# A change to a kernel

A Trainium2 kernel in raw Bass. Each change is traced through the code before it is run; then its result is given, and at the end why.

## The inputs

The reference program's inputs, by name, type and shape:

~~~text
L0_attn_x: float32 [1, 2048, 256]
L0_attn_Wq: float32 [256, 256]
L0_attn_Wk: float32 [256, 256]
L0_attn_Wv: float32 [256, 256]
L0_attn_Wo: float32 [256, 256]
L0_attn_rms_w: float32 [256]
L0_ffn_weight: float32 [256, 256]
L0_ffn_bias: float32 [256]
L1_attn_Wq: float32 [256, 256]
L1_attn_Wk: float32 [256, 16]
L1_attn_Wv: float32 [256, 16]
L1_attn_Wo: float32 [256, 256]
L1_attn_bo: float32 [256]
L1_ffn_SU_ug: float32 [256]
L1_ffn_SU_dp: float32 [1024]
L1_ffn_Wscale_ug: float32 [2048]
L1_ffn_Wscale_dp: float32 [256]
L1_ffn_W_up: float32 [1024, 256]
L1_ffn_W_gate: float32 [1024, 256]
L1_ffn_W_down: float32 [256, 1024]
L2_attn_Wu: float32 [256, 256]
L2_attn_bu: float32 [256]
L2_attn_Wv: float32 [256, 256]
L2_attn_bv: float32 [256]
L2_attn_Wg1: float32 [64, 256]
L2_attn_bg1: float32 [64]
L2_attn_Wg2: float32 [256, 64]
L2_attn_bg2: float32 [256]
L2_attn_conv_w: float32 [256, 1, 3]
L2_attn_conv_b: float32 [256]
L2_ffn_W_fc: float32 [1024, 256]
L2_ffn_W_proj: float32 [256, 1024]
L3_attn_wq_comp: float32 [256, 64]
L3_attn_wq_up: float32 [64, 2048]
L3_attn_wk: float32 [256, 128]
L3_attn_wv: float32 [256, 128]
L3_attn_q_norm_w: float32 [128]
L3_attn_k_norm_w: float32 [128]
L3_attn_sink_logit: float32 [16]
L3_attn_out_w1: float32 [4, 512, 256]
L3_attn_out_w2: float32 [1024, 256]
L3_ffn_gate_w: int32 [1024, 256]
L3_ffn_gate_scale: float32 [1024]
L3_ffn_up_w: int32 [1024, 256]
L3_ffn_up_scale: float32 [1024]
L3_ffn_down_w: int32 [256, 1024]
L3_ffn_down_scale: float32 [256]
~~~

## The kernel

This version passes the check below. Parts that the changes do not touch are left out, as marked.

~~~python
import math
from contextlib import ExitStack
import numpy as np
import concourse.bass as bass
from concourse import mybir
F32 = mybir.dt.float32
BF16 = mybir.dt.bfloat16
I32 = mybir.dt.int32
ALU = mybir.AluOpType
ACT = mybir.ActivationFunctionType
AX = mybir.AxisListType
P = 128
T = 2048
E = 256
KT = E // P
NT = T // P
CH = 512
NC = T // CH
TPC = CH // P
H = 16
D0 = E // H
# ... lines 22 to 28 left out
F_BANK, T_BANK = 4, 6
# ... lines 30 to 48 left out
def constants():
# ... lines 50 to 53 left out
    freq = (f(1.0 / 1024.0) ** np.linspace(0.0, 1.0, D0 // 4, dtype=f)).astype(f)
    freq = np.concatenate([freq, np.zeros(D0 // 4, f)])
# ... lines 56 to 58 left out
    c["rope0"] = np.ascontiguousarray(rope.reshape(2, NT, P, D0).transpose(2, 0, 1, 3))
# ... lines 60 to 66 left out
    heads = (np.arange(E) // D0).reshape(KT, P).T
    c["qdecay"] = (r[heads][:, :, None] ** (i[None, None, :] + 1.0)).astype(f)
    c["chunkdecay"] = (r[heads] ** float(P)).astype(f)
    c["parity"] = (i[:, None] // D0 % 2 == np.arange(2)[None, :]).astype(f)
    c["pairdiag"] = (i[:, None] // D0 % 2 == np.arange(32)[None, :] // D0).astype(f)
# ... lines 72 to 83 left out
    c["denrow"] = (i[:, None] == 32 * np.arange(4)[None, :] + D0).astype(f)
# ... lines 85 to 92 left out
def setup(nc, ctx):
# ... lines 94 to 118 left out
    def view(off, shape, dt=F32):
# ... lines 120 to 127 left out
        if len(shape) > 2:
            names = "abcdef"[:len(shape) - 1]
            ap = ap.rearrange(f"p ({' '.join(names)}) -> p {' '.join(names)}", **dict(zip(names, shape[1:])))
# ... lines 131 to 164 left out
        last = dve.bn_stats(k.stats[:, j, :], R[:, j, :])
    st.link(last)
    for j in range(TPC):
        last = dve.bn_aggr(k.mv[:, j, :], k.stats[:, j, :])
# ... lines 169 to 175 left out
        last = dve.tensor_scalar(X[:, j, :], R[:, j, :], k.mv[:, j, 0:1], k.rstd[:, j:j + 1],
                                 ALU.subtract, ALU.mult)
# ... lines 178 to 183 left out
RD0 = D0 // 4
# ... lines 185 to 188 left out
def l0_alloc(k):
# ... lines 190 to 212 left out
    a.wo = take([P, KT, E])
    a.rope = take([P, 2, NT, D0])
# ... lines 215 to 238 left out
def l0_sp(k, sp, I):
# ... lines 240 to 247 left out
    for dst, src in [(a.wv, w("L0_attn_Wv")), (a.rope, I["rope0"]), (k.ident[:, :], I["ident"]), (a.kdecay, I["kdecay"]),
                     (a.parity, I["parity"]), (a.qdecay, I["qdecay"])]:
        sp.dma_start(dst, src).then_inc(a.ld1, 16)
    for dst, src in [(a.dmask, I["dmask"]), (a.cdecay, I["chunkdecay"]), (a.pair, I["pairdiag"])]:
        sp.dma_start(dst, src).then_inc(a.ld2, 16)
    for c in range(1, NC):
        turned_x(c)
    for dst, src in [(a.wo, w("L0_attn_Wo")), (a.rmsw, I["L0_attn_rms_w"])]:
        sp.dma_start(dst, src).then_inc(a.ldx, 16)
# ... lines 257 to 259 left out
def l0_pe(k, pe):
# ... lines 261 to 287 left out
    def scores(t):
# ... lines 289 to 291 left out
        for kt in range(KT):
            for g in range(4):
                r = slice(32 * g, 32 * g + 32)
# ... lines 295 to 297 left out
    def out(t):
# ... lines 299 to 305 left out
        for kt in range(KT):
            for g in range(4):
                r = slice(32 * g, 32 * g + 32)
# ... lines 309 to 316 left out
    def keys_values(t):
        pe.wait_ge(a.v_ev, min(t + 4, NT))
        pe.wait_ge(a.kd, t + 1)
        pieces = a.VM[:, t % RING0, :, :, :].rearrange("p g u (w d) -> p g (u w) d", d=D0)
# ... lines 321 to 347 left out
def l0_act(k, act, st):
    a, PS = k.l0, k.PS
    h4 = lambda ap: ap.rearrange("p (h d) -> p h d", d=D0 // 2)
# ... lines 351 to 356 left out
    def values(t):
# ... lines 358 to 360 left out
        v4 = PS[:, V0, 0:E].rearrange("p (g u d) -> p g u d", u=2, d=D0)
        act.activation(a.VM[:, t % RING0, :, 0, 0:D0], v4[:, :, 0, :], ACT.Copy)
        act.activation(a.VM[:, t % RING0, :, 1, D0:2 * D0], v4[:, :, 1, :], ACT.Copy).then_inc(a.v_ev, 1)
# ... lines 364 to 391 left out
def l0_pool(k, pool, st):
# ... lines 393 to 399 left out
    for n in range(NT + 3):
        t = n
        if t < NT:
            x = a.QK[:, t % 2, :].rearrange("p (h d) -> p h d", d=D0 // 2)[:, :, 0:RD0]
# ... lines 404 to 408 left out
            pool.tensor_tensor(a.KD[:, t % RING0, :].rearrange("p (h d) -> p h d", h=H),
                               a.QK[:, t % 2, E:2 * E].rearrange("p (h d) -> p h d", h=H),
                               bc(a.kdecay, 2, D0), ALU.mult).then_inc(a.kd, 1)
# ... lines 412 to 421 left out
def l0_dve(k, dve, st):
    a, PS = k.l0, k.PS
    def decay_scores(t):
# ... lines 425 to 429 left out
        for half in range(2):
            g = slice(2 * half, 2 * half + 2)
# ... lines 432 to 434 left out
    def rotate(t):
        dve.wait_ge(a.cp, t + 1)
        x = PS[:, QK0, :].rearrange("p (h u d) -> p h u d", u=2, d=D0 // 2)
        q = a.QK[:, t % 2, :].rearrange("p (h u d) -> p h u d", u=2, d=D0 // 2)
        cos, sin = a.rope[:, 0, t, 0:RD0], a.rope[:, 1, t, :]
        dve.tensor_tensor(a.T1[:, t % 2, :, :], PS[:, QK0, :].rearrange("p (h d) -> p h d", d=D0 // 2)[:, :, 0:RD0],
                          bc(cos, 1, 4 * H), ALU.mult)
        dve.tensor_tensor(q[:, :, 0, 0:RD0], x[:, :, 1, 0:RD0], bc(sin[:, 0:RD0], 1, 2 * H), ALU.mult)
        dve.tensor_tensor(q[:, :, 1, 0:RD0], x[:, :, 0, 0:RD0], bc(sin[:, D0 // 2:D0 // 2 + RD0], 1, 2 * H),
# ... lines 444 to 459 left out
    def mean_squares(c):
        dve.wait_ge(a.ssq, TPC * (c + 1))
        dve.wait_ge(a.kvmm, min(TPC * (c + 1) + 1, NT))
        tiles = slice(TPC * c, TPC * (c + 1))
# ... lines 464 to 467 left out
    for n in range(NT + 3):
# ... lines 469 to 480 left out
        if n == 10:
            dve.wait_ge(a.ldx, 16 * 6)
            for kt in range(KT):
                last = dve.tensor_scalar(a.wo[:, kt, :], a.wo[:, kt, :], a.rmsw[:, kt:kt + 1], None, ALU.mult)
# ... lines 485 to 495 left out
def l0_out(k, pe, n):
# ... lines 497 to 507 left out
    for j in range(TPC):
        t = TPC * c + j
        for kt in range(KT):
            last = pe.matmul(f_tile(k, j, 2 * (n % 2)), a.O[:, t, kt, :], a.wo[:, kt, :], start=kt == 0, stop=kt == KT - 1)
# ... lines 512 to 519 left out
def f_tile(k, j, bank=F_BANK):
    return k.PS[:, bank + j // 2, E * (j % 2):E * (j % 2) + E]
# ... lines 522 to 546 left out
        last = pe.matmul(k.PS[:, QK0, 0:E], k.ones[:, :], a.abs[:, kt, :], start=kt == 0, stop=kt == KT - 1)
# ... lines 548 to 562 left out
def l0f_out(k, pe, n):
# ... lines 564 to 569 left out
    for j in range(TPC):
        t = TPC * c + j
        F = f_tile(k, j, 2 * (n % 2))
# ... lines 573 to 648 left out
PARTS = 6
SROWS = PARTS * D0
MROWS = 3
QK1 = E + P
QKV1 = QK1 + D0
SPLIT_DMAS = 12
G1 = 4
NI1 = NC * (H // G1)
AHEAD1 = 7
F1_BANK = 0
T1_BANK = 2
ROWS_OF_HIGH, ROWS_OF_MID, ROWS_OF_LOW = (0, 3, 5), (1, 4), (2,)
class Plan1:
    def __init__(self):
        self.first = [0]
        self.blocks = []
        self.units = []
        self.last_unit = []
        for i in range(NI1):
            c, g = i // 4, i % 4
            for j in range(TPC * (c + 1)):
                self.blocks.append((i, j, P * max(0, j - TPC * c)))
            self.first.append(len(self.blocks))
            for t in range(TPC):
                n = P * (t + 1)
                for h in range(0, G1, 2):
                    if c == 0:
                        self.units.append((i, t, h, 2, 0, 1, n))
                    if c == 1:
                        self.units += [(i, t, h, 1, 0, 2, n), (i, t, h + 1, 1, 0, 2, n)]
                    if c == 2:
                        self.units += [(i, t, h, 1, 0, 2, CH), (i, t, h + 1, 1, 0, 2, CH), (i, t, h, 2, 2, 1, n)]
                    if c == 3:
                        self.units += [(i, t, h, 1, 0, 2, CH), (i, t, h, 1, 2, 2, n),
                                       (i, t, h + 1, 1, 0, 2, CH), (i, t, h + 1, 1, 2, 2, n)]
            self.last_unit.append(len(self.units) - 1)
        self.nb = len(self.blocks)
        self.steps = range(-AHEAD1, self.nb + 4)
        self.units_at, self.mt_at, self.den_at, self.rdt_at, self.out_at, self.turn_at, self.sum_at = {}, {}, {}, {}, {}, {}, {}
        done = 0
        for n in self.steps:
            upto = self.units_by(n)
            self.units_at[n] = range(done, upto)
            done = upto
        for i in range(NI1):
            self.mt_at[self.first[i] - 4] = i
            if i < NI1 - 2:
                self.den_at[self.first[i + 1] + 1] = i
            self.rdt_at[self.first[i + 1] + 3] = i
        self.den_at[self.nb] = NI1 - 2
        self.den_at[self.nb + 1] = NI1 - 1
        self.rdt_at[self.nb + 2] = self.rdt_at.pop(self.first[NI1 - 1] + 3)
        for c in range(NC - 1):
            s = self.nb - 20 + 5 * c
            for j in range(TPC):
                self.out_at[s + j] = (c, j)
            self.sum_at[s + TPC] = c
            self.turn_at[s + TPC + 4] = c
        self.unit_ring, self.den_ring, self.mt_ring, self.rdt_ring = {}, {}, {}, {}
        a = 0
        for n in self.steps:
            if n in self.mt_at:
                self.mt_ring[self.mt_at[n]] = a
                a += 1
            for u in self.units_at[n]:
                self.unit_ring[u] = a
                a += 1
            for ring, at in ((self.den_ring, self.den_at), (self.rdt_ring, self.rdt_at)):
                if n in at:
                    ring[at[n]] = a
                    a += 1
    def units_by(self, n):
        for i in range(NI1):
            end = self.first[i] - AHEAD1
            if n <= end:
                if i == 0:
                    return self.last_unit[0] + 1
                begin = self.first[i - 1] - AHEAD1
                size = self.last_unit[i] - self.last_unit[i - 1]
                return self.last_unit[i - 1] + 1 + size * (n - begin) // (end - begin)
# ... lines 729 to 734 stand in the diff
HADAMARD_AT1 = {P1.first[NI1 - 1] + 4: 0, P1.first[NI1 - 1] + 7: 1}
FOLD_FROM1 = P1.first[NI1 - 1] + 2
BIAS1_AT = {P1.first[8 + c] + 5: c for c in range(NC)}
def l1_alloc(k):
    k.l1 = a = Names()
    v = k.view
    o = 0
    def take(shape, dt=F32):
        nonlocal o
        n = 1
        for s in shape[1:]:
            n *= s
        ap = v(o, shape, dt)
        o += n * (4 if dt == F32 else 2) // 4
        return ap
    a.QS = take([P, H, T], BF16)
    a.KS = take([P, T], BF16)
    a.VX = take([P, NT, 32])
    a.AN = take([P, H // 4, T])
    probabilities = o
    a.PB = take([P, 3, 4, CH])
    normed = probabilities - H // 4 * T
    part = 3 * CH // 2
    homes = [probabilities, probabilities + 3 * part, normed, normed + 3 * part]
    a.hb, a.mb, a.lb = ([v(at + part * i, [P, 3, CH], BF16) for at in homes] for i in range(3))
    a.r1 = v(normed + 6 * part, [P, 3, CH])
    a.OT = take([P, 2, CH])
    a.w = take([P, KT, QKV1])
    a.wo = take([P, H // 4, E])
    a.bias = take([P, E])
    a.mq = take([P, P])
    a.mk = take([P, P])
    a.mqb = take([P, P], BF16)
    a.mkb = take([P, P], BF16)
    a.denrow = take([P, G1])
    a.krow = take([P, 4])
    a.kpart = take([P, 2, CH], BF16)
    a.NM = take([P, 2, TPC, G1])
    a.MA = take([P, 2, 2, TPC, G1])
    a.Mr = take([P, TPC, G1])
    a.Mp = take([P, 2, TPC, MROWS, G1], BF16)
    a.MT = take([P, 2, CH], BF16)
    a.RT = take([P, 2, TPC, G1])
# ... lines 778 to 783 stand in the diff
    a.stack = [s("l1_even_parts_stacked"), s("l1_odd_parts_stacked")]
    a.s1, a.m1, a.nm, a.mp = s("l1_maxima_scores"), s("l1_maxima_bank_drained"), s("l1_maxima"), s("l1_maxima_parts")
    a.mrow = s("l1_maxima_rows")
    a.s2, a.e2, a.pv, a.ot = s("l1_scores"), s("l1_scores_bank_drained"), s("l1_values"), s("l1_values_evacuated")
    a.rx, a.an, a.biased = s("l1_sum_inverse_spread"), s("l1_heads_normed"), s("l1_x_biased")
L1_LOADS = 16 * 8
def l1_sp(k, sp, I):
    a = k.l1
    w = lambda n: I[n].rearrange("(t p) e -> p t e", p=P)
    for dst, src in [(a.w[:, :, 0:E], w("L1_attn_Wq")), (a.w[:, :, E:QK1], w("L1_attn_Wk")),
                     (a.w[:, :, QK1:QKV1], w("L1_attn_Wv")), (a.bias, I["L1_attn_bo"].partition_broadcast(P)),
                     (a.mq, I["mask_q"]), (a.mk, I["mask_k"]), (a.denrow, I["denrow"]), (a.krow, I["krow"])]:
        sp.dma_start(dst, src).then_inc(a.ld, 16)
    def stack(c, part, rows):
        for p in rows:
            for m in range(KT):
                sp.dma_start(a.QS[p:SROWS:PARTS, HP * m:HP * (m + 1), CH * c:CH * (c + 1)],
                             part[c][:, m, :]).then_inc(a.stack[c % 2], 16)
    def stack_chunk(c):
        sp.wait_ge(a.ev, HIGHS1[c][0])
        if c >= 2:
            sp.wait_ge(a.stack[c % 2], 16 * SPLIT_DMAS)
        stack(c, a.hb, ROWS_OF_HIGH)
        sp.wait_ge(a.mid, c + 1)
        stack(c, a.mb, ROWS_OF_MID)
        sp.wait_ge(a.low, 2 * c + 1)
        stack(c, a.lb, ROWS_OF_LOW)
    def maxima_rows(i):
        c, g = i // 4, i % 4
        sp.wait_ge(a.m1, P1.mt_ring[i] + 1)
        if i >= 1:
            sp.wait_ge(a.mrow, 16 * i)
        sp.dma_start(a.QS[SROWS:SROWS + MROWS, G1 * g:G1 * (g + 1), CH * c:CH * (c + 1)],
                     a.MT[0:MROWS * G1, i % 2, :]).then_inc(a.mrow, 16)
# ... lines 818 to 832 stand in the diff
    if (c, half) == (0, 0):
        pe.wait_ge(a.ld, L1_LOADS)
        pe.wait_ge(k.l0.sq, NT)
    if (c, half) == (0, 1):
        pe.wait_ge(a.res, 1)
    if (c, half) == (1, 0):
        pe.wait_ge(a.res, 2)
        pe.wait_ge(a.ev, VALUES1[0])
    if (c, half) == (1, 1):
        pe.wait_ge(a.res, 3)
    if c == 2:
        pe.wait_ge(k.r_done, len(EARLY))
    if c == 3:
        pe.wait_ge(a.res, RES1[1])
        pe.wait_ge(a.ev, VALUES1[1])
    first = 6 if c < 2 else 4 * (c - 2)
    for m in ([(0, 1), (2,)][half] if c < 2 else range(3)):
        b = first + (m - 2 * half if c < 2 else m)
        for kt in range(KT):
            last = pe.matmul(PS[:, b, :], a.w[:, kt, P * m:P * (m + 1)], k.XT[:, kt, CH * c:CH * (c + 1)],
                             start=kt == 0, stop=kt == KT - 1)
    last.then_inc(a.prj, 1)
    if c < 2 and half == 0:
        return
    for j in range(TPC):
        t = TPC * c + j
        for kt in range(KT):
            last = pe.matmul(PS[:, first + (1 if c < 2 else 3), D0 * t:D0 * (t + 1)], k.XT[:, kt, P * t:P * (t + 1)],
                             a.w[:, kt, QK1:], start=kt == 0, stop=kt == KT - 1)
    last.then_inc(a.prj, 1)
def l1_high(k, act, c, half):
    a, PS = k.l1, k.PS
    act.wait_ge(a.prj, HIGHS1[c][half])
    first = 6 if c < 2 else 4 * (c - 2)
    part, banks = (slice(0, 2), 2) if c < 2 and half == 0 else (slice(2, 3), 1) if c < 2 else (slice(0, 3), 3)
    act.activation(a.hb[c][:, part, :], PS[:, first:first + banks, :], ACT.Copy).then_inc(a.ev, 1)
    if c < 2 and half == 0:
        return
    act.wait_ge(a.prj, VALUES1[c])
    act.activation(a.VX[:, TPC * c:TPC * (c + 1), 0:D0],
                   PS[:, first + (1 if c < 2 else 3), TPC * D0 * c:TPC * D0 * (c + 1)].rearrange("p (j d) -> p j d", d=D0),
                   ACT.Copy).then_inc(a.ev, 1)
def l1_middle(k, act, c):
    a = k.l1
    act.wait_ge(a.res, RES1[c])
    act.activation(a.mb[c], a.r1, ACT.Copy).then_inc(a.mid, 1)
def l1_residual(k, dve, c, half):
    a, PS = k.l1, k.PS
    dve.wait_ge(a.ev, HIGHS1[c][half])
    if c >= 1 and half == 0:
        dve.wait_ge(a.mid, c)
        dve.wait_ge(a.low, 2 * c - 1)
    first = 6 if c < 2 else 4 * (c - 2)
    part, banks = (slice(0, 2), 2) if c < 2 and half == 0 else (slice(2, 3), 1) if c < 2 else (slice(0, 3), 3)
    dve.tensor_tensor(a.r1[:, part, :], PS[:, first:first + banks, :], a.hb[c][:, part, :], ALU.subtract).then_inc(a.res, 1)
def l1_low(k, dve, c):
    a = k.l1
    dve.wait_ge(a.mid, c + 1)
    dve.wait_ge(a.res, RES1[c])
    dve.tensor_tensor(a.lb[c], a.r1, a.mb[c], ALU.subtract).then_inc(a.low, 1)
def l1_keys(k, dve, st, c):
    a = k.l1
    if c >= 1:
        dve.wait_ge(a.low, 2 * c)
    st.link(dve.tensor_scalar(a.kpart[:, 0, :], a.hb[c][:, 2, :], a.krow[:, 0:1], a.krow[:, 1:2], ALU.mult, ALU.add))
    st.link(dve.scalar_tensor_tensor(a.kpart[:, 1, :], a.mb[c][:, 2, :], a.krow[:, 2:3], a.kpart[:, 0, :],
                                     ALU.mult, ALU.add))
    dve.wait_ge(a.low, 2 * c + 1)
    dve.scalar_tensor_tensor(a.KS[:, CH * c:CH * (c + 1)], a.lb[c][:, 2, :], a.krow[:, 3:4], a.kpart[:, 1, :],
                             ALU.mult, ALU.add).then_inc(a.low, 1)
def l1_set(k, pool, st):
    a = k.l1
    pool.memset(a.VX[:, :, D0:D0 + 1], 1.0)
    st.link(pool.memset(a.VX[:, :, D0 + 1:32], 0.0))
    pool.memset(a.wo, 0.0).then_inc(a.z, 1)
    pool.wait_ge(a.ld, L1_LOADS)
    pool.tensor_copy(a.mqb, a.mq).then_inc(a.z, 1)
    pool.tensor_copy(a.mkb, a.mk).then_inc(a.z, 1)
def l1_pe(k, pe):
    a, PS = k.l1, k.PS
    PSb = PS[:, :, :].bitcast(BF16)
    flat = PS[:, :, :].rearrange("p b n -> p (b n)")
    pe.wait_ge(a.res, RES1[2])
    pe.wait_ge(a.ev, VALUES1[2])
    pe.wait_ge(a.z, 3)
    def unit(u):
        i, t, h0, nh, kc0, nkc, n = P1.units[u]
        c, g = i // 4, i % 4
        x = P1.unit_ring[u]
        if u == 0 or P1.units[u - 1][0] // 4 != c:
            pe.wait_ge(a.stack[c % 2], 16 * SPLIT_DMAS * (c // 2 + 1))
            pe.wait_ge(a.low, 2 * c + 2)
        if x >= 2:
            pe.wait_ge(a.m1, x - 1)
        for e in range(nh):
            q = a.QS[0:SROWS, G1 * g + h0 + e, CH * c + P * t:CH * c + P * (t + 1)]
            for b in range(nkc):
                kc = kc0 + b
                o = 2 * CH * (x % 2) + CH * (nkc * e + b)
                w = n if kc == c else CH
                last = pe.matmul(flat[:, o:o + w], q, a.KS[0:SROWS, CH * kc:CH * kc + w], start=True, stop=kc < c)
            if kc == c:
                last = pe.matmul(flat[:, o + n - P:o + n], k.identb[:, :], a.mqb, start=False, stop=True)
        last.then_inc(a.s1, 1)
    def free_pair(x):
        if x >= 2:
            pe.wait_ge(a.m1, x - 1)
        return 2 * (x % 2)
    def turn_maxima(i):
        b = free_pair(P1.mt_ring[i])
        pe.wait_ge(a.mp, i + 1)
        for t in range(TPC):
            last = pe.transpose(PSb[0:MROWS * G1, b, P * t:P * (t + 1)],
                                a.Mp[:, i % 2, t, :, :].rearrange("p a h -> p (a h)"), k.identb[:, :])
        last.then_inc(a.s1, 1)
    def score(n, r):
        i, j, lo = P1.blocks[n]
        c, g = i // 4, i % 4
        x = G1 * n + r
        if n == P1.first[i] and r == 0:
            pe.wait_ge(a.mrow, 16 * (i + 1))
        if x >= 3:
            pe.wait_ge(a.e2, x - 2)
        b = 4 + x % 3
        rows = SROWS + MROWS
        last = pe.matmul(PS[:, b, lo:CH], a.KS[0:rows, P * j:P * (j + 1)], a.QS[0:rows, G1 * g + r, CH * c + lo:CH * (c + 1)],
                         start=True, stop=j < TPC * c)
        if j >= TPC * c:
            last = pe.matmul(PS[:, b, lo:lo + P], k.identb[:, :], a.mkb, start=False, stop=True)
        last.then_inc(a.s2, 1)
    def value(n):
        i, j, lo = P1.blocks[n]
        c = i // 4
        if j == 0 and i >= 1:
            pe.wait_ge(a.ot, i)
        pe.wait_ge(a.e2, G1 * (n + 1))
        for r in range(G1):
            last = pe.matmul(PS[32 * r:32 * r + 32, 7, lo:CH], a.VX[:, j, :], a.PB[:, n % 3, r, lo:CH],
                             start=j == 0, stop=j == TPC * (c + 1) - 1)
        last.then_inc(a.pv, 1)
    def sums(i):
        pe.wait_ge(a.ot, i + 1)
        if i >= NI1 - 2:
            b = T1_BANK + i - (NI1 - 2)
            pe.wait_ge(k.xt_done, 3 * NC - 1)
        else:
            b = free_pair(P1.den_ring[i])
        for t in range(TPC):
            last = pe.matmul(PS[:, b, G1 * t:G1 * (t + 1)], a.OT[:, i % 2, P * t:P * (t + 1)], a.denrow, start=True, stop=True)
        last.then_inc(a.s1, 1)
    def turn_inverse(i):
        if i >= NI1 - 2:
            b = 4 + i - (NI1 - 2)
            pe.wait_ge(a.e2, G1 * P1.nb)
        else:
            b = free_pair(P1.rdt_ring[i])
        pe.wait_ge(a.rx, i + 1)
        for t in range(TPC):
            last = pe.transpose(PS[:, b, P * t:P * (t + 1)], a.RX[:, i % 2, t, :, :].rearrange("p r d -> p (r d)"),
                                k.ident[:, :])
        last.then_inc(a.s1, 1)
    def out(c, j):
# ... lines 995 to 1006 stand in the diff
        units = list(P1.units_at[n])
        half = (len(units) + 1) // 2
        scored = 0 <= n + 1 < P1.nb
        if n in P1.mt_at:
            if n < 0:
                pe.wait_ge(a.res, RES1[LAST1])
                pe.wait_ge(a.ev, VALUES1[LAST1])
            turn_maxima(P1.mt_at[n])
        if scored:
            score(n + 1, 0)
        for u in units[:half]:
            unit(u)
        if scored:
            score(n + 1, 1)
        if 0 <= n < P1.nb:
            value(n)
        if scored:
            score(n + 1, 2)
        for u in units[half:]:
            unit(u)
        if scored:
            score(n + 1, 3)
        if n in P1.den_at:
            sums(P1.den_at[n])
        if n in P1.rdt_at:
            turn_inverse(P1.rdt_at[n])
        if n in P1.out_at:
            out(*P1.out_at[n])
        if n in P1.turn_at:
            tail_pe(k, pe, NC * 3 + P1.turn_at[n], P1.turn_at[n], T1_BANK)
    for j in range(TPC):
        out(NC - 1, j)
    hadamard_pe(k, pe)
    tail_pe(k, pe, NC * 4 - 1, NC - 1)
def l1_act(k, act, st):
    a, PS = k.l1, k.PS
    def exps(n):
        i, j, lo = P1.blocks[n]
        if n == 0:
            for par in range(2):
                act.wait_ge(a.stack[par], 16 * SPLIT_DMAS)
        if n >= 3:
            act.wait_ge(a.pv, n - 2)
        for r in range(G1):
            x = G1 * n + r
            act.wait_ge(a.s2, x + 1)
            act.activation(a.PB[:, n % 3, r, lo:CH], PS[:, 4 + x % 3, lo:CH], ACT.Exp, scale=D0 ** -0.5).then_inc(a.e2, 1)
    def values_out(i):
        act.wait_ge(a.pv, P1.first[i + 1])
        if i >= 2:
            act.wait_ge(a.m1, P1.rdt_ring[i - 2] + 1)
        act.activation(a.OT[:, i % 2, :], PS[:, 7, :], ACT.Copy).then_inc(a.ot, 1)
    for n in P1.steps:
        if 0 <= n + 1 < P1.nb:
            exps(n + 1)
        if n + 1 in P1.first[1:]:
            values_out(P1.first.index(n + 1) - 1)
        if n in P1.turn_at:
            tail_act(k, act, 3 * NC + P1.turn_at[n], P1.turn_at[n], T1_BANK)
    tail_act(k, act, 4 * NC - 1, NC - 1)
def l1_pool(k, pool, st):
    a = k.l1
    def add_bias(c):
        pool.wait_ge(k.tr_done, AT0[1, c] + 1)
        X = k.X[:, TPC * c:TPC * (c + 1), :]
        pool.tensor_tensor(X, X, bc(a.bias, 1, TPC), ALU.add).then_inc(a.biased, 1)
    def parts(i):
        if i // 4 < 2:
            pool.wait_ge(a.m1, P1.unit_ring[P1.last_unit[i]] + 1)
        else:
            pool.wait_ge(a.nm, i - 7)
        if i >= 2:
            pool.wait_ge(a.s1, P1.mt_ring[i - 2] + 1)
        nm = a.NM[:, i % 2, :, :]
        part = lambda p: a.Mp[:, i % 2, :, p, :]
        st.link(pool.tensor_copy(part(0), nm))
        st.link(pool.tensor_tensor(a.Mr, nm, part(0), ALU.subtract))
        st.link(pool.tensor_copy(part(1), a.Mr))
        pool.tensor_tensor(part(2), a.Mr, part(1), ALU.subtract).then_inc(a.mp, 1)
    def spread(i):
        pool.wait_ge(a.m1, P1.den_ring[i] + 1)
        if i >= 2:
            pool.wait_ge(a.s1, P1.rdt_ring[i - 2] + 1)
        pool.tensor_copy(a.RX[:, i % 2, :, :, :], bc(a.RT[:, i % 2, :, :], 3, 32)).then_inc(a.rx, 1)
    for n in P1.steps:
        if n in P1.mt_at:
            parts(P1.mt_at[n])
# ... lines 1094 to 1102 left out
def l1_dve(k, dve, st):
# ... lines 1104 to 1106 left out
    def unit(u):
# ... lines 1108 to 1114 left out
        dst = a.NM[:, i % 2, t, h0:h0 + nh] if c < 2 else a.MA[:, i % 2, kc0 // 2, t, h0:h0 + nh]
        if nh == 2:
            src = flat[:, o:o + 2 * CH].rearrange("p (h n) -> p h n", h=2)[:, :, 0:n]
        else:
            src = flat[:, o:o + CH * (nkc - 1) + n]
        dve.tensor_reduce(dst, src, AX.X, ALU.max, negate=True).then_inc(a.m1, 1)
    def combine(i):
        dve.wait_ge(a.m1, P1.unit_ring[P1.last_unit[i]] + 1)
        dve.tensor_tensor(a.NM[:, i % 2, :, :], a.MA[:, i % 2, 0, :, :], a.MA[:, i % 2, 1, :, :], ALU.min).then_inc(a.nm, 1)
    def inverse(i):
        x = P1.den_ring[i]
        dve.wait_ge(a.s1, x + 1)
        b = 2 * (x % 2) if i < NI1 - 2 else T1_BANK + i - (NI1 - 2)
        if i >= 2:
            dve.wait_ge(a.rx, i - 1)
        dve.reciprocal(a.RT[:, i % 2, :, :], PS[:, b, 0:TPC * G1].rearrange("p (t r) -> p t r", t=TPC)).then_inc(a.m1, 1)
    def maxima_rows(i):
        x = P1.mt_ring[i]
        dve.wait_ge(a.s1, x + 1)
        if i >= 2:
            dve.wait_ge(a.mrow, 16 * (i - 1))
        dve.tensor_copy(a.MT[0:MROWS * G1, i % 2, :], PSb[0:MROWS * G1, 2 * (x % 2), 0:CH]).then_inc(a.m1, 1)
    def normed(i):
        c, g = i // 4, i % 4
        x = P1.rdt_ring[i]
        b = 2 * (x % 2) if i < NI1 - 2 else 4 + i - (NI1 - 2)
# ... lines 1141 to 1145 left out
        dve.tensor_tensor(a.AN[:, g, CH * c:CH * (c + 1)], a.OT[:, i % 2, :], PS[:, b, :], ALU.mult).then_inc(a.m1, 1)
    for n in P1.steps:
        if n in P1.mt_at:
            maxima_rows(P1.mt_at[n])
# ... lines 1150 to 1159 left out
        if n in P1.rdt_at:
            normed(P1.rdt_at[n])
        if n in HADAMARD_AT1:
            hadamard_sums(k, dve, st, HADAMARD_AT1[n])
        if n in P1.sum_at:
            c = P1.sum_at[n]
            dve.wait_ge(a.biased, c + 1)
            tail_dve(k, dve, st, 2 * NC + c, c, bank=F1_BANK)
    dve.wait_ge(a.biased, NC)
    tail_sum(k, dve, 3 * NC - 1, NC - 1, bank=F1_BANK)
# ... lines 1170 to 1190 left out
        last = pe.matmul(PS[:, n % 2, :], a.gate[:, kt, P * it:P * (it + 1)], k.XT[:, kt, CH * c:CH * (c + 1)],
                         start=kt == 0, stop=kt == KT - 1)
# ... lines 1193 to 1196 left out
        last = pe.matmul(PS[:, 2 + n % 2, :], a.up[:, kt, P * it:P * (it + 1)], k.XT[:, kt, CH * c:CH * (c + 1)],
                         start=kt == 0, stop=kt == KT - 1)
    last.then_inc(a.u_mm, 1)
def glu_pe(k, pe, a, s, between=None, early=0, front=None):
    def up(c, first=0):
        for it in range(first, HT):
# ... lines 1203 to 1206 left out
    for c in range(NC):
# ... lines 1208 to 1212 left out
        for j in range(TPC):
            for it in range(HT):
                last = pe.matmul(f_tile(k, j), a.h[:, c % 2, it, P * j:P * (j + 1)], a.down[:, it, :],
# ... lines 1216 to 1225 left out
def glu_silu(k, act, a, c, it, gate_scale=None):
# ... lines 1227 to 1234 left out
        for it in range(HT):
# ... lines 1236 to 1247 left out
        for it in range(HT):
# ... lines 1249 to 1295 left out
def l1f_sp(k, sp, I):
# ... lines 1297 to 1299 left out
    for dst, src in [(a.raw[:, 0, :, :], r(I["L1_ffn_W_up"])), (a.raw[:, 1, :, :], r(I["L1_ffn_W_gate"])),
# ... lines 1301 to 1304 left out
        sp.dma_start(dst, src).then_inc(a.ld, 16)
# ... lines 1306 to 1322 left out
def hadamard_sums(k, dve, st, m):
    a = k.l1f
    if m == 0:
        dve.wait_ge(a.ld, 16 * 8)
        dve.wait_ge(k.l1.s2, G1 * P1.first[NI1 - 1])
# ... lines 1328 to 1333 left out
def fold_down(k, pool, st, i):
# ... lines 1335 to 1338 left out
    src, dst = (a.bfd, a.rawd) if m == 2 else (a.rawd, a.bfd)
    x = src.rearrange("p (q u m) e -> p q u m e", u=2, m=m)
    y = dst.rearrange("p (q u m) e -> p q u m e", u=2, m=m)
# ... lines 1342 to 1344 left out
    last = pool.tensor_tensor(y[:, q, 1, :, :], x[:, q, 0, :, :], x[:, q, 1, :, :], ALU.subtract)
# ... lines 1346 to 1349 left out
def hadamard_out(k, dve, n):
# ... lines 1351 to 1353 left out
    if n < 8:
        m, kt, cols = n // 4, n % 4 // 2, slice(CH * (n % 2), CH * (n % 2) + CH)
        last = dve.scalar_tensor_tensor((a.up, a.gate)[m][:, kt, cols], PS[:, b, :], a.su[:, kt:kt + 1], a.sc[:, m, cols],
                                        ALU.mult, ALU.mult)
# ... lines 1358 to 1413 left out
def l2_sp(k, sp, I):
# ... lines 1415 to 1417 left out
    for dst, src in [(a.wu, r(I["L2_attn_Wu"])), (a.wv, r(I["L2_attn_Wv"])), (a.wg1, r(I["L2_attn_Wg1"])),
# ... lines 1419 to 1421 left out
        sp.dma_start(dst, src).then_inc(a.ld, 16)
# ... lines 1423 to 1428 left out
        last = pe.matmul(PS[0:64, 0, :], a.wg1[:, kt, :], k.XT[:, kt, CH * c:CH * (c + 1)], start=kt == 0, stop=kt == KT - 1)
# ... lines 1430 to 1437 left out
        last = pe.matmul(PS[:, 2, :], a.wu[:, kt, P * r:P * (r + 1)], X(kt), start=kt == 0, stop=kt == KT - 1)
# ... lines 1439 to 1446 left out
        last = pe.matmul(PS[:, 3, :], a.wv[:, kt, P * r:P * (r + 1)], X(kt), start=kt == 0, stop=kt == KT - 1)
# ... lines 1448 to 1460 left out
def l2_pe(k, pe):
    a = k.l2
    for c in range(NC):
# ... lines 1464 to 1472 left out
        for j in range(TPC):
            F = f_tile(k, j)
# ... lines 1475 to 1483 left out
    for it in range(EARLY2):
# ... lines 1485 to 1570 left out
        last = dve.scalar_tensor_tensor(y[:, 0:hi], x[:, t0 + 1:t0 + hi + 1], a.cw[:, kt, 2:3], y[:, 0:hi],
                                        ALU.mult, ALU.add)
# ... lines 1573 to 1660 left out
def ternary_act(k, act, c, it):
    a = k.l2f
    if (c, it) not in TERNARY_ACT:
        return
    m, step, half = TERNARY_ACT[c, it]
    cols = slice(HALF2 * half, HALF2 * (half + 1))
# ... lines 1667 to 1679 left out
def ternary_dve(k, dve, c, it):
# ... lines 1681 to 1690 left out
    cols = slice(HALF2 * half, HALF2 * (half + 1))
# ... lines 1692 to 1699 left out
        last = dve.tensor_tensor(q, q, sc, ALU.mult)
    elif step == 2:
        dve.wait_ge(a.wb_s, 4 * m + 2 + half + 1)
        last = dve.tensor_tensor(sign if m == 0 else q, q, sign, ALU.mult)
    elif step == 3:
        last = dve.tensor_tensor(q, q, w, ALU.subtract)
    else:
        last = dve.tensor_tensor(q, q, w, ALU.add)
# ... lines 1708 to 1749 left out
    c, it = n // HT, n % HT
# ... lines 1751 to 1756 left out
def l2f_pe(k, pe):
    a, PS = k.l2f, k.PS
    up = lambda c, it: l2f_up(k, pe, c, it)
    def down(c, j, half):
        for it in range(HT // 2 * half, HT // 2 * (half + 1)):
            last = pe.matmul(f_tile(k, j), a.h[:, c % 2, it, P * j:P * (j + 1)], a.down[:, it, :],
# ... lines 1763 to 1772 left out
    for it in range(EARLY2, HT):
# ... lines 1774 to 1790 left out
def l2f_act(k, act, st):
    a = k.l2f
    def square(c, it):
        n = HT * c + it
        act.wait_ge(a.h_s, n + 1)
        if it == 0:
            if c >= 2:
                act.wait_ge(a.ssq, c - 1)
            dst = a.acc[:, c % 2, :]
        else:
# ... lines 1801 to 1804 left out
            dst = a.sq[:, it % 2, :]
        act.activation(dst, a.h[:, c % 2, it, :], ACT.Square).then_inc(a.sq_s, 1)
    for c in range(NC):
        for it in range(HT):
# ... lines 1809 to 1824 left out
        for it in range(1, HT):
# ... lines 1826 to 1845 left out
        for it in range(HT):
# ... lines 1847 to 1931 left out
def l3_sp(k, sp, I):
# ... lines 1933 to 1944 left out
    for dst, src in loads:
        sp.dma_start(dst, src).then_inc(a.ld, 16)
# ... lines 1947 to 1993 left out
def l3_pe(k, pe):
# ... lines 1995 to 2035 left out
    def project(t, r):
        pe.wait_ge(a.b6, L3_USES["qc", t // TPC][0])
        side_free(("project", t, r))
        cols = slice(CH * r, CH * (r + 1))
        for b, rows in ((6, slice(0, QC3)), (7, slice(QC3, P))):
# ... lines 2041 to 2048 left out
    def scores(n):
# ... lines 2050 to 2059 left out
        for i in range(G3):
            for e in range(2):
                q = slice(WIN3 * e, WIN3 * (e + 1))
# ... lines 2063 to 2072 left out
    def values(n):
# ... lines 2074 to 2080 left out
        for e, v in ((0, a.VO), (1, a.V)):
            q = slice(WIN3 * e, WIN3 * (e + 1))
            last = pe.matmul(A[:, :, q], v[:, t, :], a.PT[:, n % 2, :, q], start=True, stop=True)
        last.then_inc(a.o, 1)
    def out(n):
# ... lines 2086 to 2090 left out
        for i in range(G3):
            h = G3 * g + i
            last = pe.matmul(f_tile(k, t % TPC), a.AT[:, n % 4, i, :], a.W12[:, h, :], start=h == 0, stop=h == H - 1)
# ... lines 2094 to 2134 left out
    for it in range(EARLY3):
# ... lines 2136 to 2235 left out
    for it in range(EARLY3):
        glu_silu(k, act, k.l3f, 0, it, k.l3f.gs)
    tail_act(k, act, NC * 8 - 1, NC - 1)
def l3_pool(k, pool, st):
# ... lines 2240 to 2255 left out
    def add(t, half):
        pool.wait_ge(a.q_rot, t + 1)
        hs = slice(H // 2 * half, H // 2 * (half + 1))
        pool.tensor_tensor(a.Q[:, t % 2, hs, 0:ROT], a.T1[:, hs, :], a.T2[:, hs, :], ALU.add).then_inc(a.q_add, 1)
    def rms(n):
        t, hs = n // GT3, slice(G3 * (n % GT3), G3 * (n % GT3) + G3)
        pool.wait_ge(a.q_ms, t + 1)
        pool.tensor_tensor(a.rq[:, t, hs], a.rq[:, t, hs], k.mhalf[:, 0:G3], ALU.pow).then_inc(a.q_rs, 1)
    def normalise(n):
        t, hs = n // GT3, slice(G3 * (n % GT3), G3 * (n % GT3) + G3)
# ... lines 2266 to 2294 left out
def l3_dve(k, dve, st):
# ... lines 2296 to 2302 left out
    def rotate_keys(c):
# ... lines 2304 to 2308 left out
        tiles = slice(TPC * c, TPC * (c + 1))
        rotate(a.Kb, a.T1k, a.T2k, a.rope[:, 0, tiles, :], a.rope[:, 1, tiles, :], a.k_rot)
    def keys_ms(c):
        tiles = slice(TPC * c, TPC * (c + 1))
# ... lines 2313 to 2315 left out
    def keys_norm(c):
        tiles = slice(TPC * c, TPC * (c + 1))
# ... lines 2318 to 2335 left out
    def maxima(n):
        t, hs = n // GT3, slice(G3 * (n % GT3), G3 * (n % GT3) + G3)
# ... lines 2338 to 2349 left out
    def sums(n):
        t, hs = n // GT3, slice(G3 * (n % GT3), G3 * (n % GT3) + G3)
# ... lines 2352 to 2371 left out
        last = n >= NG3
# ... lines 2373 to 2412 left out
def l3f_sp(k, sp, I):
# ... lines 2414 to 2419 left out
    for dst, src in [(whole(0, KT), r(I["L3_ffn_gate_w"])), (whole(1, KT), r(I["L3_ffn_up_w"])),
                     (whole(2, HT), r(I["L3_ffn_down_w"])), (a.scd, I["L3_ffn_down_scale"].partition_broadcast(P)),
                     (a.gs, I["L3_ffn_gate_scale"]), (a.us, I["L3_ffn_up_scale"])]:
        sp.dma_start(dst, src).then_inc(a.ld, 16)
L3F_PIECES = 12
def l3f_shift(k, pool, i):
# ... lines 2426 to 2428 left out
    m, cols = i // 4, slice(CH * (i % 4), CH * (i % 4 + 1))
# ... lines 2430 to 2468 left out
def host_inputs(inputs):
# ... lines 2470 to 2478 left out
    wq = np.reshape(inputs["L1_attn_Wq"], (E, KT, HP, D0))
# ... lines 2480 to 2483 left out
def build(nc, I, out, upto=8):
# ... lines 2485 to 2524 left out
    I = {n[3:]: nc.dram_tensor(n, a.shape, mybir.dt.from_np(a.dtype), kind="ExternalInput").ap()
         for n, a in arrays.items()}
# ... lines 2527 to 2530 left out
~~~

## The check

Each version is built for the chip and then run in the instruction-level simulator with its race detector on. The run must end, and the outputs must be finite and agree with the reference within bounds. A version can fail by a data race, a semaphore race, a deadlock, NaN or inf, wrong values, a read of memory that it has not written, or a refusal by the build. The simulator fills memory that was never written with NaN and refuses most reads of bytes that still belong to an earlier tile. The race detector takes semaphore waits and drains, with what follows from them, as order. Queue order serves between TensorE's matmuls and transposes, except in the row-tile case below; on another engine it does not order a compute instruction's write after an earlier compute instruction's read, whatever the distance. It also counts as data races, when nothing orders them, two engines on one PSUM bank and 32-partition quadrant, reads included; two matmuls from different row tiles of one tiling mode into one bank and quadrant; and two Pool instructions in which different Q7 cores both read or both write the same 16 partitions, the cores being counted from each operand's start partition. A wait on an engine's compute instruction covers its earlier compute instructions. Most reads of SBUF or PSUM bytes last written under another tensor's name are refused, padding included.

## Change 1, to the kernel above

~~~diff
--- before.py
+++ after.py
@@ -729,6 +729,7 @@
         return len(self.units)
 P1 = Plan1()
 FIRST1, LAST1 = -AHEAD1, NC - 1
+JOINED1 = [i for i in range(NI1 - 1) if i % 2 == 1]
 HIGHS1 = [(1, 2), (4, 5), (7, 7), (9, 9)]
 VALUES1 = [3, 6, 8, 10]
 RES1 = [2, 4, 5, 6]
@@ -778,6 +779,7 @@
     a.RX = take([P, 2, TPC, G1, 32])
     assert o <= 41000, o
     s = k.sem
+    a.joined = s("l1_heads_joined")
     a.ld, a.ldo, a.z = s("l1_weights_loaded"), s("l1_wo_loaded"), s("l1_buffers_set")
     a.prj, a.ev = s("l1_projected"), s("l1_high_and_v_evacuated")
     a.res, a.mid, a.low = s("l1_residual"), s("l1_middle_part"), s("l1_low_part")
@@ -818,15 +820,27 @@
     sp.wait_ge(a.z, 1)
     wo = I["L1_attn_Wo"].rearrange("(g r d) e -> r d g e", r=4, d=D0)
     for r in range(4):
-        sp.dma_start(a.wo[32 * r:32 * r + D0, :, :], wo[r]).then_inc(a.ldo, 16)
+        low, high = slice(32 * r, 32 * r + D0), slice(32 * r + D0, 32 * r + 2 * D0)
+        for dst, src in ((a.wo[low, 0:2, :], wo[r][:, 0:4:2, :]), (a.wo[high, 0:2, :], wo[r][:, 1:4:2, :]),
+                         (a.wo[low, 2:4, :], wo[r][:, 2:4, :])):
+            sp.dma_start(dst, src).then_inc(a.ldo, 16)
+    def join(i):
+        c, g = i // 4, i % 4
+        sp.wait_ge(a.m1, P1.rdt_ring[i] + 1)
+        for r in range(4):
+            sp.dma_start(a.AN[32 * r + D0:32 * r + 2 * D0, g - 1, CH * c:CH * (c + 1)],
+                         a.AN[32 * r:32 * r + D0, g, CH * c:CH * (c + 1)]).then_inc(a.joined, 16)
     stack_chunk(0)
     stack_chunk(1)
     maxima_rows(0)
     stack_chunk(2)
     maxima_rows(1)
     stack_chunk(3)
-    for i in range(2, NI1):
-        maxima_rows(i)
+    for n in P1.steps:
+        if P1.mt_at.get(n, 0) >= 2:
+            maxima_rows(P1.mt_at[n])
+        if n in P1.rdt_at and P1.rdt_at[n] in JOINED1:
+            join(P1.rdt_at[n])
 def l1_project(k, pe, c, half):
     a, PS = k.l1, k.PS
     pe.wait_ge(k.xt_done, AT0[1, c] + 1)
@@ -995,12 +1009,14 @@
         t = TPC * c + j
         if j == 0:
             pe.wait_ge(a.m1, P1.rdt_ring[4 * c + 3] + 1)
+            pe.wait_ge(a.joined, 16 * 4 * min(2 * c + 2, len(JOINED1)))
             pe.wait_ge(k.r_done, NC * 2 + c)
         if t == 0:
-            pe.wait_ge(a.ldo, 16 * 4)
+            pe.wait_ge(a.ldo, 16 * 12)
             pe.wait_ge(a.m1, P1.mt_ring[NI1 - 1] + 1)
-        for g in range(4):
-            last = pe.matmul(f_tile(k, j, F1_BANK), a.AN[:, g, P * t:P * (t + 1)], a.wo[:, g, :], start=g == 0, stop=g == 3)
+        pairs = ((0, 0), (2, 1)) if c < NC - 1 else ((0, 0), (2, 2), (3, 3))
+        for g, w in pairs:
+            last = pe.matmul(f_tile(k, j, F1_BANK), a.AN[:, g, P * t:P * (t + 1)], a.wo[:, w, :], start=g == 0, stop=w == pairs[-1][1])
         if j == TPC - 1:
             last.then_inc(k.f_ready, 1)
     for n in P1.steps:
~~~

### Trace

1. The diff in order.
- `JOINED1`: the odd `i` below 15, so 1, 3, 5, 7, 9, 11, 13, seven entries.
- `a.joined`: a new semaphore.
- The `a.wo` loads: twelve DMAs on `a.ldo` instead of four, with high rows filled in slots 0 and 1.
- `join(i)`: four SBUF-to-SBUF DMAs from `a.AN` slot g into slot g-1, each `.then_inc(a.joined, 16)`.
- SP order: joins are interleaved with `maxima_rows` by step.
- `out`: a wait on `a.joined`, `a.ldo` at 192, and two matmuls per tile for c<3 or three for c=3.

2. Do the weights meet the right heads? `wo[r]` has axes d, g, e. `[:, 0:4:2, :]` puts groups 0 and 2 in the low rows of slots 0 and 1, and `[:, 1:4:2, :]` puts groups 1 and 3 in the high rows. Slots 2 and 3 get groups 2 and 3 in the low rows. For c=0 the pairs are (0,0),(2,1): AN slot 0 holds group 0 low and group 1 high, and AN slot 2 holds groups 2 and 3. For c=3, `join(13)` merges g=1 into slot 0, and 15 is not joined, so (0,0),(2,2),(3,3) is right. The flags are `start=g == 0` and `stop=w == pairs[-1][1]`, where w is 1 or 3. Each is true exactly once, on the first and last matmul.

3. What lies in the unjoined high rows of AN slots 2 and 3 for c=3? `VX` column 16 is 1.0 and columns 17..31 are 0.0, so those rows are finite after `normed`. The high rows of `a.wo` slots 2 and 3 are zero from `pool.memset(a.wo, 0.0)`, so the product is zero. The loads follow `sp.wait_ge(a.z, 1)`, which that memset increments first. Shapes are [16,2,256] on both sides of each load.

4. Is the `a.ldo` count whole? 4 times 3 DMAs give 192, and `16 * 12` is 192. No further increment is printed, so the wait needs all of them. Later tiles run on PE after that wait. Closed.

5. Is a join ordered with the DVE writes? `normed(i)` writes all 128 partitions of `a.AN[:, g, ...]` and increments `a.m1` to `rdt_ring[i] + 1`. `sp.wait_ge(a.m1, P1.rdt_ring[i] + 1)` covers it. `normed(i-1)`, which wrote the destination columns, is an earlier DVE instruction with a smaller ring number, so the same wait covers it. The source rows 32r..32r+15 and the destination rows 32r+16..32r+31 are in different slots, and the four DMAs are disjoint. Both sides take their partitions from dim 0. Closed.

6. Can the new SP order stop the kernel? Block counts per i are 4, 8, 12 and 16 by chunk, so `first` runs 0, 4, 8, 12, 16, 24, 32, 40, 48, 60, 72, 84, 96, 112, 128, 144, 160 and `nb` = 160. `mt_at` gives i=2 at step 4, i=3 at 8, i=4 at 12. `join(1)` stands at `first[2]+3` = 11, between maxima 3 and 4. It waits for `normed(1)` of step 11, while PE needs the rows of i=4 only at step 15. In the middle, `join(7)` is at 51 and maxima 9 at 56. Last, `join(13)` is at 131 and maxima 15 at 140. `get(n, 0) >= 2` skips i=0 and 1, which are issued by hand. Every join waits only for work of its own step, and no cycle forms.

7. What does `out` wait for, and which increments can meet it? Each join gives 4*16 = 64. `out(0,0)` is at step `nb - 20` = 140 and waits for `16 * 4 * min(2, 7)` = 128. `out(1,0)` at 145 waits for 256, `out(2,0)` at 150 for 384, and `out(3,0)` after the loop for 448. The joins stand at steps 11, 19, 35, 51, 75, 99 and 131, so SP may have issued all seven, 28 DMAs and 448 in total, before PE reaches the first of these waits.

8. Does something force joins 1 and 3 to finish before join 5 can increment? Inside `join` the only wait is on `a.m1`, a DVE count. Between joins SP runs `maxima_rows`, whose waits are `a.m1` and `sp.wait_ge(a.mrow, 16 * i)`. The latter covers completion of the maxima-row DMAs only. The printed DVE code never waits for `a.joined`, so `a.m1` carries nothing of it, and the printed PE code waits for it only in `out`. Nothing printed orders the completion of `join(3)` before the increments of `join(5)`.

9. Could the common SP queue give that order? In the Trainium skill's DMA page, completion is not FIFO per issuing engine. With DMAs in flight on one semaphore, a later one's increments can fill the count of an earlier one. So 128 can be reached with increments from `join(5)` or `join(13)` while a DMA of `join(3)` has not landed. The matmul `a.AN[:, 2, ...]` with `a.wo[:, 1, :]` would then read columns 0..511 with high rows still 1 and 0. The same holds at 256 and 384. Only 448 is the full total and safe.

10. Is the neighbouring code built against this? `maxima_rows` has `sp.wait_ge(a.mrow, 16 * i)` before its next DMA, and `stack_chunk` waits for `16 * SPLIT_DMAS` before reusing `a.stack[c % 2]`. Each keeps later increments back until the lower count is complete. `join` has no such wait on `a.joined`.

11. Remaining places. Dropping two matmuls per tile alters no PSUM bank. `f_ready` still sits on the last matmul of j=3. The high rows of AN for c=3 slot 0 come from `join(13)`, which the 448 wait covers.

12. Weighing. Placement, arithmetic and progress hold. The fault is the partial waits on `a.joined` at 128, 256 and 384, each of which different DMA increments can meet. It holds on every schedule because no ordering edge exists. The unordered AN read by the matmul is the same fault seen as data and comes after the wait. The forecast is a semaphore race at the first `out` wait.

Verdict before the run: it fails with a semaphore race (chance of passing: 6 in 100).

### Result

The version failed with a semaphore race.

~~~text
SemaphoreRace: PE (I-5195) waits for semaphore $138 l1_heads_joined >= 128, which can be met by SP (I-170) (incremented it to 16), SP (I-171) (incremented it to 32), SP (I-172) (incremented it to 48), SP (I-173) (incremented it to 64), SP (I-178) (incremented it to 80), SP (I-179) (incremented it to 96), SP (I-180) (incremented it to 112), SP (I-181) (incremented it to 128) and also by SP (I-222) (incremented it to 336), SP (I-223) (incremented it to 352), SP (I-224) (incremented it to 368), SP (I-225) (incremented it to 384), SP (I-233) (incremented it to 400), SP (I-234) (incremented it to 416), SP (I-235) (incremented it to 432), SP (I-236) (incremented it to 448): on hardware the wait may pass after either.
~~~

## Trying a fix

Steps 8 to 10 found this: PE's wait for `l1_heads_joined` >= 128 counts I-170 to I-181, joins 1 and 3, yet I-222 to I-236, joins 11 and 13, can fill it. Each `join` must wait for its predecessors' full count; one wait there also mends 256 and 384.

~~~diff
--- before.py
+++ after.py
@@ -828,4 +828,6 @@
         c, g = i // 4, i % 4
         sp.wait_ge(a.m1, P1.rdt_ring[i] + 1)
+        if i >= 2:
+            sp.wait_ge(a.joined, 16 * 4 * JOINED1.index(i))
         for r in range(4):
             sp.dma_start(a.AN[32 * r + D0:32 * r + 2 * D0, g - 1, CH * c:CH * (c + 1)],
~~~

The SP waits are 64, 128, up to 384, each the full total issued so far, so every later increment follows those that the `out` wait counts. SP waits only for DMAs already issued, which adds no cycle. The remaining risk is a fault the race hid, such as a left-out access to `a.AN` or `a.wo`; the printed layout and weights show none. A pass is expected. Chance of passing: 88 in 100.

The patched version passed the check.

The passing run confirms that the new waits close the semaphore race and that SP still makes progress; the patched version was not run on a chip. It is a cure, but gives up overlap between joins. "Each `join` must wait" is too strong: the first has no predecessor, and joins 3, 7 and 11 need no wait, since `min(2 * c + 2, len(JOINED1))` counts joins in pairs.

## Why change 1 failed

A wait for a partial count of DMA increments is sound only if every increment that it does not count is ordered after the wait, or after the increments that it does count. The Trainium skill's DMA page gives the reason: completion is not FIFO per issuing engine, so by that page a chip could pass the wait before an earlier join has landed. Before the change `a.AN` had no DMA joins, and `out` waited on DVE's `a.m1`.

The trace in hindsight. Steps 7 to 10 decided it, and they hold: the partial counts, the missing wait in `join`, the queue that gives no completion order, and the neighbouring code that has such waits. The message does not name `join(5)`, the example of steps 8 and 9, but that join had no wait on `a.joined` either. Step 12's "on every schedule" is right of the missing edge; a stale read also needs a particular completion timing. One side remark is false: step 11 says "Dropping two matmuls per tile", but for c=3 three of four remain, so one is dropped; nothing rested on it. The pass agrees with steps 2 to 6 on weights, the `a.ldo` count and progress, with the patched version's extra waits.

To carry over. When a change adds several DMA groups on one semaphore and a reader waits for a partial total, check that the increments beyond that total are ordered after the reader's wait, or after the full count of the groups within it, since queue order does not give completion order.
